# A change to a kernel

A Trainium2 kernel in raw Bass. Each change is traced through the code before it is run; then its result is given, and at the end why.

## The inputs

From the reference program:

~~~python
kernel_name = 'mk_prb_d1_jaxref_r4_9f1a00'
~~~

The reference program's inputs, by name, type and shape:

~~~text
L0_attn_x: float32 [4, 1024, 256]
L0_attn_miu_x: float32 [1, 1, 256]
L0_attn_lambda_: float32 [5, 1, 1, 256]
L0_attn_A_lora: float32 [256, 160]
L0_attn_B_lora: float32 [5, 32, 256]
L0_attn_td_miu: float32 [1, 1, 256]
L0_attn_td_A: float32 [256, 64]
L0_attn_td_B: float32 [64, 256]
L0_attn_u: float32 [4, 64]
L0_attn_Wr: float32 [256, 256]
L0_attn_Wk: float32 [256, 256]
L0_attn_Wv: float32 [256, 256]
L0_attn_Wg: float32 [256, 256]
L0_attn_Wo: float32 [256, 256]
L0_attn_gn_gamma: float32 [256]
L0_attn_gn_beta: float32 [256]
L0_ffn_w_gate: float32 [704, 256]
L0_ffn_w_up: float32 [704, 256]
L0_ffn_w_down: float32 [256, 704]
~~~

## The kernel

This version passes the check below. Parts that the changes do not touch are left out, as marked.

~~~python
from contextlib import ExitStack
import concourse.bass as bass
from concourse import mybir
F32 = mybir.dt.float32
F32R = mybir.dt.float32r
I32 = mybir.dt.int32
U32 = mybir.dt.uint32
ALU = mybir.AluOpType
ACT = mybir.ActivationFunctionType
AX = mybir.AxisListType
P = 128
B, T, C = 4, 1024, 256
L = 128
CHUNKS = T // L
HALVES = C // P
HS = 64
H = C // HS
UNITS = B * H
N = B * L
R_LORA, TD_R, MIXES = 32, 64, 5
I = 704
BLOCK = 16
HI = I // 2
NB = HI // BLOCK
POOL_QUERIES = (2, 3, 4)
MASKED = 5
KT = -(-I // P)
REST = I - (KT - 1) * P
PIECE = I
GU_PIECES = 2 * C * I // P // PIECE
PIECES = 3 * C * I // P // PIECE
GU_TILES = 2 * I // P
LEVELS = [1 << n for n in range(7)]
W_MIX, K_MIX, V_MIX, R_MIX, G_MIX = range(MIXES)
LN_EPS = 1e-5
GN_EPS = 1e-5 * H
MAGIC = 1.5 * 2.0 ** 22
BELOW = 1.0 - 2.0 ** -24
EXPONENT = 0x7F800000
MIU_X, LAMBDA, TD_MIU, U_BONUS, GAMMA, BETA = 0, 2, 12, 14, 16, 18
VECS = 20
HBS = HALVES * B
DT_AT = {m: 2 * HBS * L - 2 * HBS * L // m for m in LEVELS + [L]}
MASK_AT = {m: L - L // m for m in LEVELS}
class Count:
    def __init__(self):
        self.n, self.base, self.per_step, self.step = 0, 0, 0, 0
    def next_step(self, step):
        if isinstance(step, int) and step == 1:
            self.base = self.n
        else:
            self.per_step = self.per_step or self.n
        self.n, self.step = 0, step - 1
    def one(self):
        self.n += 1
        return 1
    def total(self):
        return self.step * self.per_step + (self.base + self.n)
def through(step, n=1):
    return step * n + n
def before(step, n=1):
    return step * n
def later(step):
    return not isinstance(step, int) or step > 0
def bcast(ap, n):
    shape = list(ap.shape) + [n]
    return ap.unsqueeze(len(ap.shape)).broadcast_to(shape)
def build(nc, x, vecs, w_lora, b_lora, td_a, td_b, w_proj, w_gu, w_dn, ident, masks, head_ones, out):
    with ExitStack() as ctx:
        def sb(name, shape, dt=F32):
            return ctx.enter_context(nc.sbuf_tensor(name, shape, dt))
        ident_sb = sb("ident_sb", [P, P])
        masks_sb = sb("masks_sb", [P, L], U32)
        vec = sb("vec", [P, VECS])
        wproj = sb("wproj", [P, 5, HALVES, C])
        walora = sb("walora", [P, HALVES, 2 * P])
        wblora = sb("wblora", [P, MIXES, C])
        wtda = sb("wtda", [P, HALVES, P])
        wtdb = sb("wtdb", [P, C])
        bonus_w = sb("bonus_w", [P, HALVES, 2])
        expo = sb("expo", [P, UNITS])
        wsc = sb("wsc", [P, 2, 2, PIECE // BLOCK])
        raw = sb("raw", [P, 6 * PIECE])
        wgu_hi = sb("wgu_hi", [P, HALVES, 2 * I], F32R)
        wgu_lo = sb("wgu_lo", [P, HALVES, 2 * I], F32R)
        wdn = sb("wdn", [P, KT, C])
        xl = sb("xl", [P, B, C])
        xn = sb("xn", [P, B, C])
        lnst = sb("lnst", [P, B, 6])
        lns = sb("lns", [P, 4, B])
        xnt = sb("xnt", [P, HALVES * B, L + 1])
        xnt0 = xnt[:, :, 1:L + 1]
        xqt_hi = sb("xqt_hi", [P, HALVES, N], F32R)
        xqt_lo = sb("xqt_lo", [P, HALVES, N], F32R)
        xv = sb("xv", [P, B * C])
        xmg = sb("xmg", [P, B * C])
        xq = sb("xq", [P, B * C])
        xsc = sb("xsc", [P, 2, B * C // BLOCK])
        dxt = sb("dxt", [P, HALVES, N])
        xmt = sb("xmt", [P, HALVES, N])
        lh = sb("lh", [P, 2, N])
        xx = sb("xx", [P, MIXES, HALVES, N])
        tdh = sb("tdh", [P, N])
        ee = sb("ee", [P, HALVES, N])
        dt = sb("dt", [P, 2 * HBS * L])
        kk = sb("kk", [P, HBS, L])
        rr = sb("rr", [P, HBS, 2, L])
        vv = sb("vv", [P, B, C])
        gg = sb("gg", [P, HALVES, N])
        rk = sb("rk", [P, HBS, L])
        bon = sb("bon", [P, B, H])
        att = sb("att", [P, UNITS, L])
        ktok = sb("ktok", [P, HALVES * B, P])
        state = sb("state", [P, HALVES * B, HS])
        yy = sb("yy", [P, B, C])
        gnst = sb("gnst", [P, UNITS, 6])
        gns = sb("gns", [P, 5, UNITS])
        zz = sb("zz", [P, HALVES, N])
        sg = sb("sg", [P, 2, HI])
        hv = sb("hv", [P, 4, HI])
        hmg = sb("hmg", [P, 2, HI])
        hsc = sb("hsc", [P, 2, 2, NB])
        fo = sb("fo", [P, B, C])
        end = 0
        def in_raw(width):
            nonlocal end
            end += width
            return raw[:, end - width:end]
# ... lines 129 to 133 left out
        pair = [ctx.enter_context(nc.psum_tensor(f"pair{n}", [P, 1024], F32)) for n in range(2)]
        ft = ctx.enter_context(nc.psum_tensor("ft", [P, 1024], F32))
        gu = ctx.enter_context(nc.psum_tensor("gu", [P, 1024], F32))
        dn = ft[:, 768:1024]
        def sem(name):
            return ctx.enter_context(nc.semaphore(name))
        s_const, s_raw = sem("s_const"), sem("s_raw")
        s_xl, s_store = sem("s_xl"), sem("s_store")
        s_txn, s_txq, s_lora, s_miu, s_tda, s_wmm = sem("s_txn"), sem("s_txq"), sem("s_lora"), sem("s_miu"), sem("s_tda"), sem("s_wmm")
        s_kmm, s_vmm, s_rmm, s_gmm, s_bonmm = sem("s_kmm"), sem("s_vmm"), sem("s_rmm"), sem("s_gmm"), sem("s_bonmm")
        s_lev, s_tk, s_ymm, s_kv, s_tyn, s_omm = sem("s_lev"), sem("s_tk"), sem("s_ymm"), sem("s_kv"), sem("s_tyn"), sem("s_omm")
        s_gu, s_trh, s_dn, s_wt = sem("s_gu"), sem("s_trh"), sem("s_dn"), sem("s_wt")
        s_res, s_xnt, s_lh, s_xqt, s_tdh, s_dec = sem("s_res"), sem("s_xnt"), sem("s_lh"), sem("s_xqt"), sem("s_tdh"), sem("s_dec")
        s_k, s_v, s_r, s_g, s_ktok, s_z0 = sem("s_k"), sem("s_v"), sem("s_r"), sem("s_g"), sem("s_ktok"), sem("s_z0")
        s_sg, s_hxt, s_wev, s_keep = sem("s_sg"), sem("s_hxt"), sem("s_wev"), sem("s_keep")
        s_init, s_lnvar, s_xn, s_xm, s_mix, s_tree = sem("s_init"), sem("s_lnvar"), sem("s_xn"), sem("s_xm"), sem("s_mix"), sem("s_tree")
        s_bon, s_rup, s_msk, s_y, s_gnvar, s_state = sem("s_bon"), sem("s_rup"), sem("s_msk"), sem("s_y"), sem("s_gnvar"), sem("s_state")
        s_xql, s_wlo = sem("s_xql"), sem("s_wlo")
        s_z, s_xqn, s_att, s_hm, s_hqn, s_fo, s_wq = sem("s_z"), sem("s_xqn"), sem("s_att"), sem("s_hm"), sem("s_hqn"), sem("s_fo"), sem("s_wq")
        s_clear, s_pinit, s_dx, s_xx, s_rk, s_kup, s_vb = sem("s_clear"), sem("s_pinit"), sem("s_dx"), sem("s_xx"), sem("s_rk"), sem("s_kup"), sem("s_vb")
        s_lnr, s_yn, s_xq, s_hx, s_wsc = sem("s_lnr"), sem("s_yn"), sem("s_xq"), sem("s_hx"), sem("s_wsc")
        dve_own, act_own, pool_own = sem("dve_own"), sem("act_own"), sem("pool_own")
        dve_did, act_did, pool_did = Count(), Count(), Count()
        x_v = x.rearrange("b (c t) k -> c t b k", t=L)
        out_v = out.rearrange("b (c t) k -> c t b k", t=L)
        CONST_LOADS = 11
        weight_groups = []
# ... lines 161 to 163 left out
        GU_GROUPS = len(weight_groups)
# ... lines 165 to 170 left out
            def load(step):
                if later(step):
                    sp.wait_ge(s_res, before(step))
                    sp.wait_ge(s_xn, before(step))
                sp.dma_start(xl[:], x_v[step]).then_inc(s_xl, 16)
            def store(step):
                sp.wait_ge(s_att, through(step))
                sp.wait_ge(s_fo, through(step, 4))
                sp.dma_start(out_v[step], ot).then_inc(s_store, 16)
# ... lines 180 to 204 left out
        def _(pe):
            def head_transposes(step):
                pe.wait_ge(s_xn, through(step))
                for h in range(HALVES):
                    for b in range(B):
                        at = h * N + b * L
                        t = pe.transpose(pair[1][:, at:at + L], xn[:, b, h * P:(h + 1) * P], ident_sb[:])
                t.then_inc(s_txn, 1)
            def head_transposes_q(step):
                pe.wait_ge(s_xq, through(step))
                if later(step):
                    pe.wait_ge(s_hm, before(step, 8))
                else:
                    pe.wait_ge(s_wlo, GU_GROUPS)
                for h in range(HALVES):
                    for b in range(B):
                        at = h * N + b * L
                        t = pe.transpose(gu[:, at:at + L], xq[:, b * C + h * P:b * C + (h + 1) * P], ident_sb[:])
                t.then_inc(s_txq, 1)
            def mix(f, to):
                for h in range(HALVES):
                    mm = pe.matmul(to[:, h * N:(h + 1) * N], wblora[:, f, h * P:(h + 1) * P], lh[:, f // 4, :], start=True, stop=True)
                mm.then_inc(s_miu, 1)
            def project(to, w, f):
                for h in range(HALVES):
                    for k in range(HALVES):
                        mm = pe.matmul(to[:, h * N:(h + 1) * N], wproj[:, w, k, h * P:(h + 1) * P], xx[:, f, k, :],
                                       start=(k == 0), stop=(k == HALVES - 1))
                return mm
            def gate_up(step, u):
                b, hh = u // 2, u % 2
                if u == 0:
                    pe.wait_ge(s_xql, through(step))
                else:
                    pe.wait_ge(s_hm, before(step, 8) + u)
                terms = [(k, xs, ws) for k in range(HALVES) for xs, ws in ((xqt_hi, wgu_hi), (xqt_hi, wgu_lo), (xqt_lo, wgu_hi))]
                for part in range(2):
                    c0 = part * I + hh * HI
                    for n, (k, xs, ws) in enumerate(terms):
                        mm = pe.matmul(gu[:, part * 512:part * 512 + HI], xs[:, k, b * L:(b + 1) * L], ws[:, k, c0:c0 + HI],
                                       start=(n == 0), stop=(n == len(terms) - 1))
                mm.then_inc(s_gu, 1)
            def hidden_transposes(step, b):
                pe.wait_ge(s_hx, before(step, 8) + 2 * b + 2)
                if b:
                    pe.wait_ge(s_fo, before(step, 4) + b)
                elif later(step):
                    pe.wait_ge(s_fo, before(step, 4))
                for t in range(KT):
                    w = P if t < KT - 1 else REST
                    tr = pe.transpose(ft[0:w, t * P:(t + 1) * P], hx[:, b % 2, t * P:t * P + w], ident_sb[:])
                tr.then_inc(s_trh, 1)
            def down(step, b):
                pe.wait_ge(s_hxt, before(step, 4) + b + 1)
                for t in range(KT):
                    w = P if t < KT - 1 else REST
                    mm = pe.matmul(dn, hxt[0:w, t, :], wdn[0:w, t, :], start=(t == 0), stop=(t == KT - 1))
                mm.then_inc(s_dn, 1)
# ... lines 263 to 292 left out
            def y_transposes(step):
                pe.wait_ge(s_yn, through(step))
                for hb in range(HBS):
                    h, b = hb // B, hb % B
                    t = pe.transpose(pair[0][:, hb * P:(hb + 1) * P], yy[:, b, h * P:(h + 1) * P], ident_sb[:])
                t.then_inc(s_tyn, 1)
            def output_projection(step):
                pe.wait_ge(s_z, through(step))
                for b in range(B):
                    for k in range(HALVES):
                        mm = pe.matmul(pair[1][:, b * C:(b + 1) * C], zz[:, k, b * L:(b + 1) * L], wproj[:, 4, k, :],
                                       start=(k == 0), stop=(k == HALVES - 1))
                mm.then_inc(s_omm, 1)
            def recurrence(step, more=True):
# ... lines 307 to 311 left out
                for u in range(UNITS):
# ... lines 313 to 317 left out
                    mm = pe.matmul(pair[0][:, u * HS:(u + 1) * HS], rr[:, u // 2, hp, :], state[:, u // 2, :], start=False, stop=True)
                mm.then_inc(s_ymm, 1)
            def front(step, tail=True):
                prev = step - 1
# ... lines 322 to 333 left out
                for t in range(2):
                    for k in range(HALVES):
                        mm = pe.matmul(pair[0][:, t * N:(t + 1) * N], walora[:, k, t * P:(t + 1) * P], xmt[:, k, :],
                                       start=(k == 0), stop=(k == HALVES - 1))
                mm.then_inc(s_lora, 1)
                if tail:
                    pe.wait_ge(s_ktok, through(prev))
                    for hb in range(HBS):
                        h, b = hb // B, hb % B
                        mm = pe.matmul(pair[1][:, hb * P:(hb + 1) * P], ktok[:, hb, :], vv[:, b, h * P:(h + 1) * P], start=True, stop=True)
                    mm.then_inc(s_kv, 1)
                    down(prev, 1)
                pe.wait_ge(s_lh, through(step))
                mix(W_MIX, pair[0])
                if tail:
                    pe.wait_ge(s_state, through(prev))
                else:
                    pe.wait_ge(s_xnt, through(step))
                mix(K_MIX, pair[1])
                if tail:
                    gate_up(prev, 5)
                pe.wait_ge(s_mix, before(step, 5) + 1)
                pe.wait_ge(s_xx, before(step, 5) + 1)
                for k in range(HALVES):
                    mm = pe.matmul(pair[0][:, 0:N], wtda[:, k, :], xx[:, W_MIX, k, :], start=(k == 0), stop=(k == HALVES - 1))
                mm.then_inc(s_tda, 1)
                pe.wait_ge(s_mix, before(step, 5) + 2)
                mix(V_MIX, pair[1])
# ... lines 362 to 367 left out
                for h in range(HALVES):
                    mm = pe.matmul(pair[1][:, h * N:(h + 1) * N], wtdb[:, h * P:(h + 1) * P], tdh[:], start=True, stop=True)
                mm.then_inc(s_wmm, 1)
                if not tail:
                    weight_transposes(0)
# ... lines 373 to 410 left out
            def finish(step):
                recurrence(step, more=False)
                down(step, 0)
                gate_up(step, 4)
                hidden_transposes(step, 1)
                down(step, 1)
                gate_up(step, 5)
                gate_up(step, 6)
                gate_up(step, 7)
                hidden_transposes(step, 2)
                y_transposes(step)
                down(step, 2)
                hidden_transposes(step, 3)
                output_projection(step)
                down(step, 3)
            def levels(step, more=True, tail=True):
                level(step, 0)
                for hb in range(HBS):
                    mm = pe.matmul(pair[1][:, 2 * hb:2 * hb + 2], rk[:, hb, :], bonus_w[:, hb // B, :], start=True, stop=True)
                mm.then_inc(s_bonmm, 1)
                level(step, 1)
                gate_up(step, 0)
                level(step, 2)
                gate_up(step, 1)
                level(step, 3)
                gate_up(step, 2)
                level(step, 4)
                gate_up(step, 3)
                level(step, 5)
                if tail:
                    down(step - 1, 3)
                level(step, 6)
                if not tail:
                    weight_transposes(GU_GROUPS)
                    weight_transposes(GU_GROUPS + 1)
                    pe.wait_ge(s_wev, len(weight_groups))
                hidden_transposes(step, 0)
            pe.wait_ge(s_const, 16 * CONST_LOADS)
            head_transposes(0)
            front(0, tail=False)
            levels(0, tail=False)
            front(1)
            levels(1)
            with pe.Fori(2, CHUNKS - 1) as step:
                front(step)
                levels(step)
            front(CHUNKS - 1)
            levels(CHUNKS - 1, more=False)
            finish(CHUNKS - 1)
        @block.scalar
        def _(act):
            def head_xnt(step):
                act.wait_ge(s_txn, through(step))
                if later(step):
                    act.wait_ge(s_xx, before(step, 5))
                    act.wait_ge(s_xm, before(step))
                    act.copy(xnt[:, :, 0:1], xnt[:, :, L:L + 1]).then_inc(act_own, act_did.one())
                    act.wait_ge(act_own, act_did.total())
                act.copy(xnt0, pair[1][:].rearrange("p (n t) -> p n t", t=L)).then_inc(s_xnt, 1)
            def head_xqt(step):
                act.wait_ge(s_txq, through(step))
                if later(step):
                    act.wait_ge(s_gu, before(step, 8))
                act.copy(xqt_hi[:], gu[:].rearrange("p (h n) -> p h n", h=HALVES)).then_inc(s_xqt, 1)
            def head_xn(step):
                act.wait_ge(s_lnr, through(step))
                if later(step):
                    act.wait_ge(s_txn, before(step))
                    act.wait_ge(s_xqn, before(step))
                for b in range(B):
                    ins = act.activation(xn[:, b, :], xl[:, b, :], ACT.Identity, bias=lns[:, 2, b:b + 1], scale=lns[:, 3, b:b + 1])
                    if b < B - 1:
                        ins.then_inc(act_own, act_did.one())
                ins.then_inc(s_xn, 1)
# ... lines 485 to 507 left out
            def silu(step, u):
                act.wait_ge(s_gu, before(step, 8) + u + 1)
                if u >= 2:
                    act.wait_ge(s_hm, before(step, 8) + u - 1)
                elif later(step):
                    act.wait_ge(s_hm, before(step, 8))
                act.activation(sg[:, u % 2, :], gu[:, 0:HI], ACT.Silu).then_inc(s_sg, 1)
            def hidden(step, b):
                act.wait_ge(s_trh, before(step, 4) + b + 1)
                if b:
                    act.wait_ge(s_dn, before(step, 4) + b)
                elif later(step):
                    act.wait_ge(s_dn, before(step, 4))
                act.copy(hxt[:, 0:KT - 1, :], ft[:, 0:(KT - 1) * P].rearrange("p (t n) -> p t n", n=P)).then_inc(act_own, act_did.one())
                act.copy(hxt[0:REST, KT - 1, :], ft[0:REST, (KT - 1) * P:KT * P]).then_inc(s_hxt, 1)
            def both(ap):
                return ap.rearrange("p (h n) -> p h n", h=HALVES)
            def affine(step):
# ... lines 526 to 534 left out
            def front(step, tail=True):
                prev = step - 1
                if tail:
                    act.wait_ge(s_tk, through(prev))
                    if later(prev):
                        act.wait_ge(s_kv, before(prev))
                    act.copy(ktok[:], pair[1][:].rearrange("p (n i) -> p n i", i=P)).then_inc(s_ktok, 1)
                    silu(prev, 4)
                    hidden(prev, 1)
                act.wait_ge(s_lora, through(step))
                if later(step):
                    act.wait_ge(s_miu, before(step, 5))
                act.activation(lh[:], both(pair[0][:]), ACT.Tanh).then_inc(s_lh, 1)
                if tail:
                    silu(prev, 5)
                act.wait_ge(s_tda, through(step))
                if later(step):
                    act.wait_ge(s_wmm, before(step))
                act.activation(tdh[:], pair[0][:, 0:N], ACT.Tanh).then_inc(s_tdh, 1)
                act.wait_ge(s_kmm, through(step))
                if later(step):
                    act.wait_ge(s_tk, before(step))
                act.copy(kk[:], pair[0][:].rearrange("p (n t) -> p n t", t=L)).then_inc(s_k, 1)
                if tail:
                    hidden(prev, 2)
# ... lines 560 to 568 left out
                act.wait_ge(act_own, act_did.total())
                act.activation(dt[:, 0:HBS * L], ee[:].rearrange("p h n -> p (h n)"), ACT.Exp, scale=-1.0).then_inc(s_dec, 1)
                if not tail:
                    weight_copy(0)
# ... lines 573 to 601 left out
                if later(step):
                    act.wait_ge(s_z, before(step))
                act.activation(gg[:], both(pair[0][:]), ACT.Silu).then_inc(s_g, 1)
                if tail:
                    hidden(prev, 3)
            def finish(step):
                silu(step, 4)
                hidden(step, 1)
                silu(step, 5)
                silu(step, 6)
                silu(step, 7)
                hidden(step, 2)
                affine(step)
                hidden(step, 3)
            def levels(step, more=True, tail=True):
                silu(step, 0)
                silu(step, 1)
                silu(step, 2)
                silu(step, 3)
                keep_block(step, 5)
                keep_block(step, 6)
                if not tail:
                    weight_copy(GU_GROUPS)
                    weight_copy(GU_GROUPS + 1)
                hidden(step, 0)
                if more:
                    head_xn(step + 1)
                    head_xnt(step + 1)
            act.wait_ge(s_pinit, 1)
            head_xn(0)
            act.wait_ge(s_const, 16 * CONST_LOADS)
            head_xnt(0)
            front(0, tail=False)
            levels(0, tail=False)
            act_did.next_step(1)
            front(1)
            levels(1)
            with act.Fori(2, CHUNKS - 1) as step:
                act_did.next_step(step)
                front(step)
                levels(step)
# ... lines 643 to 647 left out
        def _(v):
            def quantise_scale(src, vbuf, sc):
                blocks = src.rearrange("p (n k) -> p n k", k=BLOCK)
                v.tensor_reduce(sc[:, 0, :], blocks, AX.X, ALU.max, apply_absolute_value=True).then_inc(dve_own, dve_did.one())
                v.wait_ge(dve_own, dve_did.total())
                v.tensor_scalar(sc[:, 0, :], sc[:, 0, :], 1.0 / 6.0, 1e-12, ALU.mult, ALU.max).then_inc(dve_own, dve_did.one())
                v.wait_ge(dve_own, dve_did.total())
                v.reciprocal(sc[:, 1, :], sc[:, 0, :]).then_inc(dve_own, dve_did.one())
                v.wait_ge(dve_own, dve_did.total())
                v.tensor_tensor(vbuf.rearrange("p (n k) -> p n k", k=BLOCK), blocks, bcast(sc[:, 1, :], BLOCK), ALU.mult).then_inc(dve_own, dve_did.one())
            def quantise_round(vbuf, mbuf):
                v.wait_ge(dve_own, dve_did.total())
                v.tensor_scalar(mbuf.bitcast(I32), vbuf.bitcast(I32), EXPONENT, None, ALU.bitwise_and).then_inc(dve_own, dve_did.one())
                v.wait_ge(dve_own, dve_did.total())
                v.tensor_scalar(mbuf, mbuf, 1.0, MAGIC, ALU.max, ALU.mult).then_inc(dve_own, dve_did.one())
                v.wait_ge(dve_own, dve_did.total())
                return v.scalar_tensor_tensor(vbuf, vbuf, BELOW, mbuf, ALU.mult, ALU.add)
            def weight_piece(n):
                if n == 0:
                    v.wait_ge(s_raw, 64)
                if n >= 2:
                    v.wait_ge(s_wsc, n - 1)
                if n == 5:
                    v.wait_ge(s_xq, 1)
                vbuf, mbuf = (xv[:, 0:PIECE], xmg[:, 0:PIECE]) if n % 2 else (hv[:, 0:2].rearrange("p u c -> p (u c)"), hmg[:].rearrange("p u c -> p (u c)"))
                quantise_scale(raw[:, n * PIECE:(n + 1) * PIECE], vbuf, wsc[:, n % 2])
                quantise_round(vbuf, mbuf).then_inc(s_wq, 1)
            def combine(st, o, count, eps, sign=1):
                m, var, d = o[:, 0, :], o[:, 1, :], o[:, 2, :]
                v.tensor_tensor(m, st[:, :, 1], st[:, :, 4], ALU.add).then_inc(dve_own, dve_did.one())
                v.tensor_tensor(d, st[:, :, 1], st[:, :, 4], ALU.subtract).then_inc(dve_own, dve_did.one())
                v.tensor_tensor(var, st[:, :, 2], st[:, :, 5], ALU.add).then_inc(dve_own, dve_did.one())
                v.wait_ge(dve_own, dve_did.total())
                v.tensor_scalar(m, m, 0.5 * sign, None, ALU.mult).then_inc(dve_own, dve_did.one())
                v.tensor_tensor(d, d, d, ALU.mult).then_inc(dve_own, dve_did.one())
                v.wait_ge(dve_own, dve_did.total())
                v.scalar_tensor_tensor(var, d, count / 4.0, var, ALU.mult, ALU.add).then_inc(dve_own, dve_did.one())
                v.wait_ge(dve_own, dve_did.total())
                return v.tensor_scalar(var, var, 1.0 / count, eps, ALU.mult, ALU.add)
            def weight_low(g):
                v.wait_ge(s_wev, g + 1)
                src, n = (ft if g % 2 else gu), len(weight_groups[g][1]) // 2
                at = (slice(None), slice(None), slice(4 * g * P, (4 * g + n) * P))
                v.tensor_tensor(wgu_lo[at].rearrange("p h (j c) -> p j h c", c=P), src[:, 0:2 * n * P].rearrange("p (j h c) -> p j h c", h=HALVES, c=P),
                                wgu_hi[at].rearrange("p h (j c) -> p j h c", c=P).bitcast(F32), ALU.subtract).then_inc(s_wlo, 1)
            def head_stats(step):
                v.wait_ge(s_xl, through(step, 16))
                for b in range(B):
                    v.bn_stats(lnst[:, b, :], xl[:, b, :]).then_inc(dve_own, dve_did.one())
                v.wait_ge(dve_own, dve_did.total())
                combine(lnst, lns, C, LN_EPS, sign=-1).then_inc(s_lnvar, 1)
            def head_quant(step):
                v.wait_ge(s_xn, through(step))
                if later(step):
                    v.wait_ge(s_xq, before(step))
                else:
                    v.wait_ge(s_wsc, 4)
                quantise_scale(xn[:].rearrange("p b c -> p (b c)"), xv[:], xsc)
                quantise_round(xv[:], xmg[:]).then_inc(s_xqn, 1)
            def shift_mix(step):
                v.wait_ge(s_dx, through(step))
                if later(step):
                    v.wait_ge(s_lora, before(step))
                for h in range(HALVES):
                    ins = v.scalar_tensor_tensor(xmt[:, h, :].rearrange("p (b t) -> p b t", b=B), dxt[:, h, :].rearrange("p (b t) -> p b t", b=B),
                                                 vec[:, MIU_X + h:MIU_X + h + 1], xnt0[:, h * B:(h + 1) * B, :], ALU.mult, ALU.add)
                    if h == 0:
                        ins.then_inc(dve_own, dve_did.one())
                ins.then_inc(s_xm, 1)
            def stream(step, f, n, src):
                v.wait_ge(s_miu, before(step, 5) + n + 1)
                if n == 0 and later(step):
                    v.wait_ge(s_gmm, before(step))
                for h in range(HALVES):
                    lam = vec[:, LAMBDA + 2 * f + h:LAMBDA + 2 * f + h + 1]
                    ins = v.scalar_tensor_tensor(xx[:, f, h, :], src[:, h * N:(h + 1) * N], lam, dxt[:, h, :], ALU.add, ALU.mult)
                    if h == 0:
                        ins.then_inc(dve_own, dve_did.one())
                ins.then_inc(s_mix, 1)
            def ffn_product(step, u):
# ... lines 728 to 732 left out
                else:
                    v.wait_ge(s_wsc, PIECES)
                v.tensor_tensor(hv[:, u % 4, :], gu[:, 512:512 + HI], sg[:, u % 2, :], ALU.mult).then_inc(s_hm, 1)
            def ffn_scale(step, u):
                v.wait_ge(s_hm, before(step, 8) + u + 1)
                if u >= 2:
                    v.wait_ge(s_hx, before(step, 8) + u - 1)
                elif later(step):
                    v.wait_ge(s_hx, before(step, 8) + u - 1)
                quantise_scale(hv[:, u % 4, :], hv[:, u % 4, :], hsc[:, u % 2])
            def ffn_round(step, u):
                quantise_round(hv[:, u % 4, :], hmg[:, u % 2, :]).then_inc(s_hqn, 1)
            def ffn_unit(step, u):
                ffn_product(step, u)
                ffn_scale(step, u)
                ffn_round(step, u)
            def add_down(step, b):
                v.wait_ge(s_dn, before(step, 4) + b + 1)
                v.wait_ge(s_res, through(step))
                to = fo if b < B - 1 else ot
                if b == B - 1:
                    v.wait_ge(s_att, through(step))
                v.tensor_tensor(to[:, b, :], dn, to[:, b, :], ALU.add).then_inc(s_fo, 1)
# ... lines 756 to 791 left out
            def y_bonus(step):
                v.wait_ge(s_ymm, through(step))
                v.wait_ge(s_vb, through(step))
                if later(step):
                    v.wait_ge(s_tyn, before(step))
                v.tensor_tensor(yy[:].rearrange("p b (h j) -> p h b j", j=P), pair[0][:].rearrange("p (h b j) -> p h b j", b=B, j=P),
                                vb.rearrange("p b (h j) -> p h b j", j=P), ALU.add).then_inc(s_y, 1)
            def y_stats(step):
                v.wait_ge(s_y, through(step))
                for u in range(UNITS):
                    b, h = u // H, u % H
                    v.bn_stats(gnst[:, u, :], yy[:, b, h * HS:(h + 1) * HS]).then_inc(dve_own, dve_did.one())
                v.wait_ge(dve_own, dve_did.total())
                combine(gnst, gns, HS, GN_EPS).then_inc(s_gnvar, 1)
            def gated(step):
                v.wait_ge(s_z0, through(step))
                v.tensor_tensor(zz[:], zz[:], gg[:], ALU.mult).then_inc(s_z, 1)
            def add_attention(step):
                v.wait_ge(s_omm, through(step))
                v.wait_ge(s_fo, before(step, 4) + 3)
                if later(step):
                    v.wait_ge(s_store, before(step, 16))
                v.tensor_tensor(ot, pair[1][:].rearrange("p (b c) -> p b c", b=B), fo[:], ALU.add).then_inc(s_att, 1)
            def front(step, tail=True):
                prev = step - 1
                if not tail:
                    shift_mix(step)
                if not tail:
                    weight_piece(0)
                    weight_piece(1)
                if tail:
                    y_bonus(prev)
                    shift_mix(step)
                    add_down(prev, 0)
                    y_stats(prev)
                    ffn_unit(prev, 4)
                    v.wait_ge(s_kv, through(prev))
                    chunk = dt[:, DT_AT[L]:DT_AT[L] + HBS]
                    v.tensor_tensor(state[:], state[:], bcast(chunk, HS), ALU.mult).then_inc(dve_own, dve_did.one())
                    v.wait_ge(dve_own, dve_did.total())
                    for q in range(2):
                        rows = slice(q * HS, q * HS + HS)
                        kv = pair[1][rows, :].rearrange("p (n j) -> p n j", j=P)[:, :, q * HS:(q + 1) * HS]
                        ins = v.tensor_tensor(state[rows, :, :], kv, state[rows, :, :], ALU.add)
                        if q == 0:
                            ins.then_inc(dve_own, dve_did.one())
# ... lines 838 to 870 left out
                        v.wait_ge(dve_own, dve_did.total())
                ins.then_inc(s_tree, 1)
                if not tail:
                    weight_piece(4)
                    weight_piece(5)
                v.wait_ge(s_r, through(step))
                v.wait_ge(s_k, through(step))
                if later(step):
                    v.wait_ge(s_bonmm, before(step))
                v.tensor_tensor(rk[:], pair[1][:].rearrange("p (n t) -> p n t", t=L), kk[:], ALU.mult).then_inc(s_rk, 1)
                v.wait_ge(s_xqt, through(step))
                v.tensor_tensor(xqt_lo[:], gu[:].rearrange("p (h n) -> p h n", h=HALVES), xqt_hi[:].bitcast(F32), ALU.subtract).then_inc(s_xql, 1)
            def finish(step):
                y_bonus(step)
                add_down(step, 0)
                y_stats(step)
                ffn_unit(step, 4)
                add_down(step, 1)
                ffn_unit(step, 5)
                ffn_unit(step, 6)
                ffn_unit(step, 7)
                gated(step)
                add_down(step, 2)
                add_attention(step)
                add_down(step, 3)
            def levels(step, more=True, tail=True):
                v.wait_ge(s_tree, through(step))
                rescale_queries(step, 0)
                v.wait_ge(s_bonmm, through(step))
                if later(step):
                    v.wait_ge(s_vb, before(step))
                v.tensor_copy(bon[:].rearrange("p b (h q) -> p h b q", q=2), pair[1][:, 0:UNITS].rearrange("p (h b q) -> p h b q", b=B, q=2)).then_inc(s_bon, 1)
                keep_level(step, 0)
                rescale_queries(step, 1)
                keep_level(step, 1)
                ffn_product(step, 0)
                ffn_scale(step, 0)
                rescale_queries(step, 2)
                ffn_round(step, 0)
                keep_level(step, 2)
                ffn_product(step, 1)
                rescale_queries(step, 3)
                ffn_scale(step, 1)
                keep_level(step, 3)
                ffn_product(step, 2)
                rescale_queries(step, 4)
                ffn_round(step, 1)
                keep_level(step, 4)
                ffn_product(step, 3)
                rescale_queries(step, 5)
                if more:
                    head_stats(step + 1)
                if tail:
                    add_down(step - 1, 3)
                rescale_queries(step, 6)
                ffn_scale(step, 2)
                ffn_round(step, 2)
                ffn_scale(step, 3)
                ffn_round(step, 3)
            v.wait_ge(s_pinit, 1)
            head_stats(0)
            v.wait_ge(s_const, 16 * CONST_LOADS)
            v.wait_ge(s_raw, 64)
            for h in range(HALVES):
                v.tensor_scalar(bonus_w[:, h, :], bonus_w[:, h, :], vec[:, U_BONUS + h:U_BONUS + h + 1], None, ALU.mult).then_inc(dve_own, dve_did.one())
            front(0, tail=False)
            levels(0, tail=False)
            dve_did.next_step(1)
            front(1)
            levels(1)
            with v.Fori(2, CHUNKS - 1) as step:
                dve_did.next_step(step)
                front(step)
                levels(step)
            dve_did.next_step(CHUNKS - 1)
# ... lines 946 to 948 left out
        @block.gpsimd
        def _(pool):
            def head_rstd(step):
                pool.wait_ge(s_lnvar, through(step))
                pool.tensor_tensor(lns[:, 3, :], lns[:, 1, :], expo[:, 0:B], ALU.pow).then_inc(pool_own, pool_did.one())
                pool.wait_ge(pool_own, pool_did.total())
                pool.tensor_tensor(lns[:, 2, :], lns[:, 0, :], lns[:, 3, :], ALU.mult).then_inc(s_lnr, 1)
            def head_scale(step):
                pool.wait_ge(s_xqn, through(step))
                if later(step):
                    pool.wait_ge(s_txq, before(step))
                pool.tensor_tensor(xq[:], xv[:], xmg[:], ALU.subtract).then_inc(pool_own, pool_did.one())
                pool.wait_ge(pool_own, pool_did.total())
                q3 = xq[:].rearrange("p (n k) -> p n k", k=BLOCK)
                pool.tensor_tensor(q3, q3, bcast(xsc[:, 0, :], BLOCK), ALU.mult).then_inc(s_xq, 1)
            def shift(step):
                pool.wait_ge(s_xnt, through(step))
                if later(step):
                    pool.wait_ge(s_xm, before(step))
                    pool.wait_ge(s_mix, before(step, 5))
                pool.tensor_tensor(dxt[:].rearrange("p h (b t) -> p (h b) t", b=B), xnt[:, :, 0:L], xnt0, ALU.subtract).then_inc(s_dx, 1)
            def add_x(step, f, n):
                pool.wait_ge(s_mix, before(step, 5) + n + 1)
                x3 = xx[:, f].rearrange("p h (b t) -> p (h b) t", b=B)
                pool.tensor_tensor(x3, x3, xnt0, ALU.add).then_inc(s_xx, 1)
            def scale_hidden(step, u):
                pool.wait_ge(s_hqn, before(step, 8) + u + 1)
                if u % 2 == 0 and u >= 4:
                    pool.wait_ge(s_trh, before(step, 4) + u // 2 - 1)
                elif u % 2 == 0 and later(step):
                    pool.wait_ge(s_trh, before(step, 4))
                to = hx[:, (u // 2) % 2, (u % 2) * HI:(u % 2 + 1) * HI]
                pool.tensor_tensor(to, hv[:, u % 4, :], hmg[:, u % 2, :], ALU.subtract).then_inc(pool_own, pool_did.one())
                pool.wait_ge(pool_own, pool_did.total())
                to = to.rearrange("p (n k) -> p n k", k=BLOCK)
                pool.tensor_tensor(to, to, bcast(hsc[:, u % 2, 0, :], BLOCK), ALU.mult).then_inc(s_hx, 1)
            def scale_weights(n):
                pool.wait_ge(s_wq, n + 1)
                piece = raw[:, n * PIECE:(n + 1) * PIECE]
                vbuf, mbuf = (xv[:, 0:PIECE], xmg[:, 0:PIECE]) if n % 2 else (hv[:, 0:2].rearrange("p u c -> p (u c)"), hmg[:].rearrange("p u c -> p (u c)"))
                pool.tensor_tensor(piece, vbuf, mbuf, ALU.subtract).then_inc(pool_own, pool_did.one())
                pool.wait_ge(pool_own, pool_did.total())
                blocks = piece.rearrange("p (n k) -> p n k", k=BLOCK)
                pool.tensor_tensor(blocks, blocks, bcast(wsc[:, n % 2, 0, :], BLOCK), ALU.mult).then_inc(s_wsc, 1)
            def rescale_keys(step, n):
                m = LEVELS[n]
                pool.wait_ge(s_lev, before(step, 7) + n + 1)
                if n:
                    pool.wait_ge(s_kup, before(step, 7) + n)
# ... lines 998 to 1001 left out
                if n in POOL_QUERIES:
                    pool.tensor_tensor(k, k, bcast(over, m), ALU.mult).then_inc(pool_own, pool_did.one())
                    pool.wait_ge(s_rup, before(step, 7) + n)
                    pool.tensor_tensor(r, r, bcast(before_r, m), ALU.mult).then_inc(s_kup, 1)
                elif m > 1:
                    pool.tensor_tensor(k, k, bcast(over, m), ALU.mult).then_inc(s_kup, 1)
                else:
                    pool.tensor_tensor(k[:, :, 0], k[:, :, 0], over, ALU.mult).then_inc(s_kup, 1)
            def y_centre(step):
                y3 = yy[:].rearrange("p b (h j) -> p (b h) j", j=HS)
                pool.wait_ge(s_gnvar, through(step))
                pool.tensor_tensor(gns[:, 3, :], gns[:, 1, :], expo[:], ALU.pow).then_inc(pool_own, pool_did.one())
                pool.tensor_tensor(y3, y3, bcast(gns[:, 0, :], HS), ALU.subtract).then_inc(pool_own, pool_did.one())
            def y_scale(step):
                y3 = yy[:].rearrange("p b (h j) -> p (b h) j", j=HS)
                pool.wait_ge(pool_own, pool_did.total())
                pool.tensor_tensor(y3, y3, bcast(gns[:, 3, :], HS), ALU.mult).then_inc(s_yn, 1)
            def front(step, tail=True):
                prev = step - 1
                shift(step)
                if tail:
                    scale_hidden(prev, 3)
                    y_centre(prev)
                    scale_hidden(prev, 4)
                else:
                    scale_weights(0)
                    scale_weights(1)
                add_x(step, W_MIX, 0)
                add_x(step, K_MIX, 1)
                if tail:
                    y_scale(prev)
                    scale_hidden(prev, 5)
                else:
                    scale_weights(2)
                add_x(step, V_MIX, 2)
                if not tail:
                    scale_weights(3)
                head_scale(step)
                add_x(step, R_MIX, 3)
                if tail:
                    scale_hidden(prev, 6)
                add_x(step, G_MIX, 4)
                if not tail:
                    scale_weights(4)
                    scale_weights(5)
                if tail:
                    scale_hidden(prev, 7)
            def finish(step):
                scale_hidden(step, 3)
                y_centre(step)
                y_scale(step)
                for u in range(4, 8):
                    scale_hidden(step, u)
            def levels(step, more=True, tail=True):
                pool.wait_ge(s_tree, through(step))
                pool.wait_ge(s_rk, through(step))
                rescale_keys(step, 0)
                rescale_keys(step, 1)
                rescale_keys(step, 2)
                scale_hidden(step, 0)
                rescale_keys(step, 3)
                pool.wait_ge(s_v, through(step))
                pool.wait_ge(s_bon, through(step))
                if later(step):
                    pool.wait_ge(s_y, before(step))
                pool.tensor_tensor(vb.rearrange("p b (h j) -> p (b h) j", j=HS), vv[:].rearrange("p b (h j) -> p (b h) j", j=HS),
                                   bcast(bon[:].rearrange("p b h -> p (b h)"), HS), ALU.mult).then_inc(s_vb, 1)
                rescale_keys(step, 4)
                scale_hidden(step, 1)
                rescale_keys(step, 5)
                rescale_keys(step, 6)
                if more:
                    head_rstd(step + 1)
                scale_hidden(step, 2)
            pool.memset(walora[:], 0.0)
            pool.memset(wblora[:], 0.0)
            pool.memset(wtda[:], 0.0)
            pool.memset(wtdb[:], 0.0).then_inc(s_clear, 1)
            pool.memset(expo[:], -0.5)
            pool.memset(xnt[:, :, 0:1], 0.0)
            pool.memset(state[:], 0.0)
            pool.memset(rr[:], 0.0)
            pool.memset(att[:], 0.0).then_inc(s_pinit, 1)
            pool.wait_ge(s_pinit, 1)
            head_rstd(0)
# ... lines 1087 to 1099 left out
def kernel(**inputs):
# ... lines 1101 to 1130 left out
    args = [nc.dram_tensor(f"in_{n}", v.shape, mybir.dt.from_np(v.dtype), kind="ExternalInput").ap() for n, v in arrays.items()]
    out = nc.dram_tensor("out", (B, T, C), F32, kind="ExternalOutput").ap()
# ... lines 1133 to 1136 left out
~~~

## The check

Each version is built for the chip and then run in the instruction-level simulator with its race detector on. The run must end, and the outputs must be finite and agree with the reference within bounds. A version can fail by a data race, a semaphore race, a deadlock, NaN or inf, wrong values, a read of memory that it has not written, or a refusal by the build. The simulator fills memory that was never written with NaN and refuses most reads of bytes that still belong to an earlier tile. The race detector takes semaphore waits and drains, with what follows from them, as order. Queue order serves between TensorE's matmuls and transposes, except in the row-tile case below; on another engine it does not order a compute instruction's write after an earlier compute instruction's read, whatever the distance. It also counts as data races, when nothing orders them, two engines on one PSUM bank and 32-partition quadrant, reads included; two matmuls from different row tiles of one tiling mode into one bank and quadrant; and two Pool instructions in which different Q7 cores both read or both write the same 16 partitions, the cores being counted from each operand's start partition. A wait on an engine's compute instruction covers its earlier compute instructions. Most reads of SBUF or PSUM bytes last written under another tensor's name are refused, padding included.

## Change 1, to the kernel above

~~~diff
--- before.py
+++ after.py
@@ -74,7 +74,8 @@
         vec = sb("vec", [P, VECS])
         wproj = sb("wproj", [P, 5, HALVES, C])
         walora = sb("walora", [P, HALVES, 2 * P])
-        wblora = sb("wblora", [P, MIXES, C])
+        wblora_hi = sb("wblora_hi", [P, MIXES, C], F32R)
+        wblora_lo = sb("wblora_lo", [P, MIXES, C], F32R)
         wtda = sb("wtda", [P, HALVES, P])
         wtdb = sb("wtdb", [P, C])
         bonus_w = sb("bonus_w", [P, HALVES, 2])
@@ -94,20 +95,22 @@
         xqt_lo = sb("xqt_lo", [P, HALVES, N], F32R)
         xv = sb("xv", [P, B * C])
         xmg = sb("xmg", [P, B * C])
-        xq = sb("xq", [P, B * C])
         xsc = sb("xsc", [P, 2, B * C // BLOCK])
         dxt = sb("dxt", [P, HALVES, N])
         xmt = sb("xmt", [P, HALVES, N])
-        lh = sb("lh", [P, 2, N])
+        lh = xmt
+        lh_hi = sb("lh_hi", [P, 2, N], F32R)
+        lh_lo = sb("lh_lo", [P, 2, N], F32R)
         xx = sb("xx", [P, MIXES, HALVES, N])
         tdh = sb("tdh", [P, N])
         ee = sb("ee", [P, HALVES, N])
         dt = sb("dt", [P, 2 * HBS * L])
+        wblora = dt[:, 0:MIXES * C].rearrange("p (f c) -> p f c", c=C)
         kk = sb("kk", [P, HBS, L])
         rr = sb("rr", [P, HBS, 2, L])
         vv = sb("vv", [P, B, C])
         gg = sb("gg", [P, HALVES, N])
-        rk = sb("rk", [P, HBS, L])
+        rk = ee[:].rearrange("p h (b t) -> p (h b) t", b=B)
         bon = sb("bon", [P, B, H])
         att = sb("att", [P, UNITS, L])
         ktok = sb("ktok", [P, HALVES * B, P])
@@ -115,7 +118,7 @@
         yy = sb("yy", [P, B, C])
         gnst = sb("gnst", [P, UNITS, 6])
         gns = sb("gns", [P, 5, UNITS])
-        zz = sb("zz", [P, HALVES, N])
+        zz = xmt
         sg = sb("sg", [P, 2, HI])
         hv = sb("hv", [P, 4, HI])
         hmg = sb("hmg", [P, 2, HI])
@@ -148,7 +151,7 @@
         s_sg, s_hxt, s_wev, s_keep = sem("s_sg"), sem("s_hxt"), sem("s_wev"), sem("s_keep")
         s_init, s_lnvar, s_xn, s_xm, s_mix, s_tree = sem("s_init"), sem("s_lnvar"), sem("s_xn"), sem("s_xm"), sem("s_mix"), sem("s_tree")
         s_bon, s_rup, s_msk, s_y, s_gnvar, s_state = sem("s_bon"), sem("s_rup"), sem("s_msk"), sem("s_y"), sem("s_gnvar"), sem("s_state")
-        s_xql, s_wlo = sem("s_xql"), sem("s_wlo")
+        s_xql, s_wlo, s_lhi, s_llo, s_bhi, s_blo = sem("s_xql"), sem("s_wlo"), sem("s_lhi"), sem("s_llo"), sem("s_bhi"), sem("s_blo")
         s_z, s_xqn, s_att, s_hm, s_hqn, s_fo, s_wq = sem("s_z"), sem("s_xqn"), sem("s_att"), sem("s_hm"), sem("s_hqn"), sem("s_fo"), sem("s_wq")
         s_clear, s_pinit, s_dx, s_xx, s_rk, s_kup, s_vb = sem("s_clear"), sem("s_pinit"), sem("s_dx"), sem("s_xx"), sem("s_rk"), sem("s_kup"), sem("s_vb")
         s_lnr, s_yn, s_xq, s_hx, s_wsc = sem("s_lnr"), sem("s_yn"), sem("s_xq"), sem("s_hx"), sem("s_wsc")
@@ -219,11 +222,12 @@
                 for h in range(HALVES):
                     for b in range(B):
                         at = h * N + b * L
-                        t = pe.transpose(gu[:, at:at + L], xq[:, b * C + h * P:b * C + (h + 1) * P], ident_sb[:])
+                        t = pe.transpose(gu[:, at:at + L], xv[:, b * C + h * P:b * C + (h + 1) * P], ident_sb[:])
                 t.then_inc(s_txq, 1)
             def mix(f, to):
                 for h in range(HALVES):
-                    mm = pe.matmul(to[:, h * N:(h + 1) * N], wblora[:, f, h * P:(h + 1) * P], lh[:, f // 4, :], start=True, stop=True)
+                    for n, (ws, ls) in enumerate(((wblora_hi, lh_hi), (wblora_lo, lh_hi), (wblora_hi, lh_lo))):
+                        mm = pe.matmul(to[:, h * N:(h + 1) * N], ws[:, f, h * P:(h + 1) * P], ls[:, f // 4, :], start=(n == 0), stop=(n == 2))
                 mm.then_inc(s_miu, 1)
             def project(to, w, f):
                 for h in range(HALVES):
@@ -343,7 +347,7 @@
                         mm = pe.matmul(pair[1][:, hb * P:(hb + 1) * P], ktok[:, hb, :], vv[:, b, h * P:(h + 1) * P], start=True, stop=True)
                     mm.then_inc(s_kv, 1)
                     down(prev, 1)
-                pe.wait_ge(s_lh, through(step))
+                pe.wait_ge(s_llo, through(step))
                 mix(W_MIX, pair[0])
                 if tail:
                     pe.wait_ge(s_state, through(prev))
@@ -447,6 +451,7 @@
                 hidden_transposes(step, 0)
             pe.wait_ge(s_const, 16 * CONST_LOADS)
             head_transposes(0)
+            pe.wait_ge(s_blo, 1)
             front(0, tail=False)
             levels(0, tail=False)
             front(1)
@@ -542,9 +547,11 @@
                     silu(prev, 4)
                     hidden(prev, 1)
                 act.wait_ge(s_lora, through(step))
+                act.activation(lh[:], both(pair[0][:]), ACT.Tanh).then_inc(s_lh, 1)
+                act.wait_ge(s_lh, through(step))
                 if later(step):
                     act.wait_ge(s_miu, before(step, 5))
-                act.activation(lh[:], both(pair[0][:]), ACT.Tanh).then_inc(s_lh, 1)
+                act.copy(lh_hi[:], lh[:]).then_inc(s_lhi, 1)
                 if tail:
                     silu(prev, 5)
                 act.wait_ge(s_tda, through(step))
@@ -630,6 +637,7 @@
             act.wait_ge(s_pinit, 1)
             head_xn(0)
             act.wait_ge(s_const, 16 * CONST_LOADS)
+            act.copy(wblora_hi[:], wblora).then_inc(s_bhi, 1)
             head_xnt(0)
             front(0, tail=False)
             levels(0, tail=False)
@@ -714,6 +722,11 @@
                     if h == 0:
                         ins.then_inc(dve_own, dve_did.one())
                 ins.then_inc(s_xm, 1)
+            def split_hidden(step):
+                v.wait_ge(s_lhi, through(step))
+                if later(step):
+                    v.wait_ge(s_miu, before(step, 5))
+                v.tensor_tensor(lh_lo[:], lh[:], lh_hi[:].bitcast(F32), ALU.subtract).then_inc(s_llo, 1)
             def stream(step, f, n, src):
                 v.wait_ge(s_miu, before(step, 5) + n + 1)
                 if n == 0 and later(step):
@@ -818,6 +831,7 @@
                     shift_mix(step)
                 if not tail:
                     weight_piece(0)
+                    split_hidden(step)
                     weight_piece(1)
                 if tail:
                     y_bonus(prev)
@@ -825,6 +839,7 @@
                     add_down(prev, 0)
                     y_stats(prev)
                     ffn_unit(prev, 4)
+                    split_hidden(step)
                     v.wait_ge(s_kv, through(prev))
                     chunk = dt[:, DT_AT[L]:DT_AT[L] + HBS]
                     v.tensor_tensor(state[:], state[:], bcast(chunk, HS), ALU.mult).then_inc(dve_own, dve_did.one())
@@ -877,7 +892,7 @@
                 v.wait_ge(s_k, through(step))
                 if later(step):
                     v.wait_ge(s_bonmm, before(step))
-                v.tensor_tensor(rk[:], pair[1][:].rearrange("p (n t) -> p n t", t=L), kk[:], ALU.mult).then_inc(s_rk, 1)
+                v.tensor_tensor(rk, pair[1][:].rearrange("p (n t) -> p n t", t=L), kk[:], ALU.mult).then_inc(s_rk, 1)
                 v.wait_ge(s_xqt, through(step))
                 v.tensor_tensor(xqt_lo[:], gu[:].rearrange("p (h n) -> p h n", h=HALVES), xqt_hi[:].bitcast(F32), ALU.subtract).then_inc(s_xql, 1)
             def finish(step):
@@ -933,6 +948,8 @@
             v.wait_ge(s_raw, 64)
             for h in range(HALVES):
                 v.tensor_scalar(bonus_w[:, h, :], bonus_w[:, h, :], vec[:, U_BONUS + h:U_BONUS + h + 1], None, ALU.mult).then_inc(dve_own, dve_did.one())
+            v.wait_ge(s_bhi, 1)
+            v.tensor_tensor(wblora_lo[:], wblora, wblora_hi[:].bitcast(F32), ALU.subtract).then_inc(s_blo, 1)
             front(0, tail=False)
             levels(0, tail=False)
             dve_did.next_step(1)
@@ -957,9 +974,9 @@
                 pool.wait_ge(s_xqn, through(step))
                 if later(step):
                     pool.wait_ge(s_txq, before(step))
-                pool.tensor_tensor(xq[:], xv[:], xmg[:], ALU.subtract).then_inc(pool_own, pool_did.one())
+                pool.tensor_tensor(xv[:], xv[:], xmg[:], ALU.subtract).then_inc(pool_own, pool_did.one())
                 pool.wait_ge(pool_own, pool_did.total())
-                q3 = xq[:].rearrange("p (n k) -> p n k", k=BLOCK)
+                q3 = xv[:].rearrange("p (n k) -> p n k", k=BLOCK)
                 pool.tensor_tensor(q3, q3, bcast(xsc[:, 0, :], BLOCK), ALU.mult).then_inc(s_xq, 1)
             def shift(step):
                 pool.wait_ge(s_xnt, through(step))
@@ -1074,7 +1091,7 @@
                     head_rstd(step + 1)
                 scale_hidden(step, 2)
             pool.memset(walora[:], 0.0)
-            pool.memset(wblora[:], 0.0)
+            pool.memset(wblora, 0.0)
             pool.memset(wtda[:], 0.0)
             pool.memset(wtdb[:], 0.0).then_inc(s_clear, 1)
             pool.memset(expo[:], -0.5)
~~~

### Trace

1. The hunks, in order.
 - `wblora` splits into `wblora_hi` and `wblora_lo`, both F32R. The fp32 original becomes a view of `dt[:, 0:1280]`.
 - `xq` is removed. `lh = xmt` and `zz = xmt` are aliases, `rk` is a view of `ee`, and `lh_hi` and `lh_lo` are new.
 - New semaphores: `s_lhi, s_llo, s_bhi, s_blo`.
 - `head_transposes_q` reads `xv`, and `mix` runs three F32R terms per half.
 - PE waits `s_llo` instead of `s_lh`, and `s_blo` once.
 - ACT writes `lh` before the `s_miu` wait, then copies `lh_hi`. One copy makes `wblora_hi`.
 - DVE gains `split_hidden` and the `wblora_lo` subtract, and writes `rk` without `[:]`.
 - Pool's `head_scale` works in place on `xv`, and its memset takes the view.

2. Space. Removed per partition: `xq`, `lh`, `rk` and `zz` at 4096 bytes each plus `wblora` at 5120, 21504 in all. Added: 2 × 5120 + 2 × 4096 = 18432. The total shrinks by 3072 bytes.

3. Is `wblora` in `dt` intact until both splits have read it? Pool clears all 1280 columns and `s_clear` follows. The DMA lines are left out, but ACT and DVE both wait `s_const` before reading. `dt` holds 2048 columns, so 5 × 256 fits. The first printed `dt` write is ACT's Exp to `dt[:, 0:HBS * L]` in `front(0)`. ACT has by then waited `s_tda`, PE issued that group after `pe.wait_ge(s_blo, 1)`, and `s_blo` follows `s_bhi`. Both reads are therefore ordered ahead of the overwrite, and the tensor's name stays `dt`.

4. Startup deadlock? PE does `head_transposes(0)`, then waits `s_blo`. DVE reaches that subtract after `head_stats(0)`, the constants and `s_bhi`. ACT makes `s_bhi` after `head_xn(0)`, which needs Pool's `s_lnr`, which needs `s_lnvar` from `head_stats(0)`. The chain ends without needing PE's `front(0)`.

5. The hidden split, step 0: `s_xm` leads to PE lora, to `s_lora`, to ACT tanh, `s_lh` 1, copy, `s_lhi` 1. DVE `split_hidden` gives `s_llo` 1, and PE mixes. DVE issues `weight_piece(0)` before it, which waits only `s_raw` 64 among cross-engine waits. Step 3: ACT waits `s_lora` 4, and `lh_hi` waits `s_miu` 15. DVE waits `s_lhi` 4 and `s_miu` 15, PE waits `s_llo` 4. Step 7: 8, 35 and 8. A cycle in the tail? DVE's `ffn_unit(prev, 4)` precedes the split and needs `silu(prev, 4)`, which ACT issues before its lora wait. ACT's `hidden(prev, 1)` needs `s_fo` through `add_down(prev, 0)`, also ahead of the split. No printed wait loops back.

6. The PSUM side of `mix`: N = 512 fp32 is one bank per half. The three terms use `start=(n == 0)` and `stop=(n == 2)` and finish one half before the other. Both operands are F32R. ACT's tanh read of `pair[0]` precedes `s_lh`, `s_lhi` and `s_llo`, so mix W cannot collide with it.

7. Three lives in `xmt`. `shift_mix` writes it, lora reads it, and tanh overwrites it after `s_lora`. `affine(prev)` is left out, but ACT's later `s_tda` wait implies PE passed `s_llo`, so `split_hidden` has read `lh` before any later ACT instruction. The next `shift_mix`: in `levels(step)` DVE passes `add_down(step - 1, 3)`, which waits `s_att`. `add_attention` waited `s_omm` first, so `output_projection` has finished reading `zz`. The earlier DVE read of `lh` is covered by `s_llo`, PE, and the `s_miu` waits in `stream`. The aliases `lh` and `zz` close.

8. `rk` over `ee`. The Exp that reads `ee` raises `s_dec`; `rk` is written after `ins.then_inc(s_tree, 1)`, whose inputs are that decay, though the tree's waits are left out. PE reads `rk` for `s_bonmm`. ACT's next `ee` writes come after `silu(step, 0)`, which waits on `gate_up(step, 0)`, later on PE than the bonus matmuls. Reuse in the next step is ordered.

9. `xv` now lives until the PE transpose. Formerly Pool's first subtract was its last reader; now PE reads it after `s_xq`, until `s_txq`. In steady state `head_quant(step)` still waits `s_xq` at `before(step)`. Does that lose PE's read? DVE ended `front(step - 1)` with `v.wait_ge(s_xqt, through(step))`, and ACT raises `s_xqt` after `s_txq`. For steps 1 to 7, PE's read precedes the next DVE write.

10. Step 0 has another writer of `xv`: `weight_piece(5)`. With n odd, `vbuf` is `xv[:, 0:PIECE]`, 704 of 1024 columns. Its gates are `v.wait_ge(s_wsc, n - 1)`, value 4, and `if n == 5: v.wait_ge(s_xq, 1)`. `s_xq` 1 means Pool has written the scaled `xv`; it is also exactly what lets PE start `head_transposes_q(0)`. Both DVE's write and PE's read are released by the same increment. Columns 0 to 703 cover b = 0, b = 1 and most of b = 2.

11. Does a different wait save it? The `s_xqt` wait that served step 9 stands after `weight_piece(5)`, as do `s_r` and `s_k` in that block. The reductions of `weight_piece(5)` touch `raw` and `wsc` first, but they are DVE's own work and give no order with PE. PE also waits `s_wlo` at `GU_GROUPS`, raised by DVE's `weight_low`, which only delays PE's read further.

12. What could still close it is a DVE wait on a PE instruction issued after `head_transposes_q(0)`, for instance an `s_miu` wait in `stream` for a later mix. The call sites of `head_transposes_q`, `weight_low` and the later streams lie in left-out parts of `front`. No printed line gives such a wait ahead of `weight_piece(5)`, and the printed guard is the one written for the old life of `xv`.

13. Pool in place: `xv` minus `xmg` into `xv`, then a `pool_own` wait, then the scale. Both Pool operands span the same partitions, and `s_xqn` orders DVE's writes. That closes.

14. Weighing. The aliases and new semaphores close. The open item is `xv` at step 0: `weight_piece(5)` overwrites it on DVE while PE may still transpose it, with `s_xq` releasing both. The detector would report an unordered read and write in SBUF before any value is compared. The left-out parts of `front` could hold a covering wait, so some doubt stays; the forecast is a data race.

Verdict before the run: it fails with a data race (chance of passing: 30 in 100).

### Result

The version failed with a data race.

~~~text
RaceCondition: Single-core race (core 0)
WRITE(xv) without proper synchronization with prior op READ(xv) which is PE instruction #85, but this WRITE is only synchronized with PE instructions through #80.
Prior Instruction I-225 :  PE Matmult wait:S[s_wlo]>=3 out=[dt.float32@gu_set:[[1024, 128], [1, 128]]] in=[dt.float32@ident_sb_set:[[128, 128], [1, 128]], dt.float32@xv_set:[[1024, 128], [1, 128]]] start_tensor_calc=True stop_tensor_calc=True is_transpose=True tile_size=(128, 128) tile_position=(0, 0) 
Current Instruction I-2521 : DVE TensorTensor wait:S[dve_own]>=63 out=[dt.float32@xv_set:[[1024, 128], [1, 704]]] in=[dt.float32@raw_set+3520:[[4224, 128], [1, 704]], dt.float32@wsc_set+132:[[176, 128], [1, 44], [0, 16]]] op=AluOpType.mult  update:S[dve_own]++1
~~~

## Trying a fix

Step 10 found this fault. The DVE write I-2521 is the 704-column TensorTensor of `weight_piece(5)`, with input `raw_set+3520`, 5 × 704. The PE read I-225, PE #85, belongs to `head_transposes_q(0)`. DVE's order reaches PE #80 only. The guard must await `s_txq`.

~~~diff
--- before.py
+++ after.py
@@ -677,5 +677,5 @@
                     v.wait_ge(s_wsc, n - 1)
                 if n == 5:
-                    v.wait_ge(s_xq, 1)
+                    v.wait_ge(s_txq, 1)
                 vbuf, mbuf = (xv[:, 0:PIECE], xmg[:, 0:PIECE]) if n % 2 else (hv[:, 0:2].rearrange("p u c -> p (u c)"), hmg[:].rearrange("p u c -> p (u c)"))
                 quantise_scale(raw[:, n * PIECE:(n + 1) * PIECE], vbuf, wsc[:, n % 2])
~~~

`s_txq` 1 follows the last transpose, hence every read of `xv`, and implies `s_xq` 1. The risk is a cycle: those transposes need `s_wlo` 3. The old `s_xqt` wait already needed them, and no `weight_low` is printed between `weight_piece(5)` and it, so those calls likely come earlier. A left-out PE wait on later DVE work, or a second hidden fault around `xmt` or `ee`, remains possible. No space changes. Chance of passing: 80 in 100.

The patched version passed the check.

The pass confirms that `s_txq` 1 orders the write of `weight_piece(5)` after the transposes without a deadlock; it was not run on a chip. This cures the fault and keeps the whole change. It orders slightly more than the fault needs: the reductions of piece 5 on `raw` and `wsc` also wait, though only the first write of `vbuf` needs to. The wait could stand just before that multiply. The forecast's order of the `weight_low` calls rested on left-out lines; the pass agrees with it.

## Why change 1 failed

The rule comes from the check: a write after another engine's read needs a wait that covers the read.

In the passing kernel PE read the separate `xq`, and `s_xq` followed `head_scale`'s read of `xv`, so the guard in `weight_piece` covered the last reader.

A chip is exposed too. The Trainium skill's architecture page says engines run independently unless a semaphore orders them and calls unsynchronised access a real hazard. Overwritten columns would corrupt the transposed activations.

The trace in hindsight. The forecast was right, by the real cause. Steps 10 and 11 decided it, and both hold.

Step 12 left open whether an unseen `s_miu` wait covered the transposes. The result settles it: DVE's order stopped short of them. Steps 3, 7 and 8 leaned partly on left-out lines (the DMA loads, `affine`, the tree's waits). The message names none of them, and the patched version, which keeps those aliases, passed.

To carry over. When a buffer is merged with another and gains a later reader on a new engine, recheck every other writer of it, startup scratch use included: a semaphore that marked the old last read may now only mark the start of the new one.
